# First version of the fused GroupNorm, pooled pair-MLP and bilinear-upsample residual kernel in raw Bass, with a five-slot image ring and hand-placed semaphores

A Trainium2 kernel in raw Bass, reviewed for correctness before it was run.

## The reference

~~~python
import numpy as np
import jax
import jax.numpy as jnp
def _softmax(x, axis=-1):
    return jax.nn.softmax(x, axis=axis)
def _gelu(x):
    return jax.nn.gelu(x, approximate=True)
def _silu(x):
    return jax.nn.silu(x)
def _sigmoid(x):
    return jax.nn.sigmoid(x)
def _layernorm(x, axis=-1, eps=1e-5):
    m = jnp.mean(x, axis=axis, keepdims=True)
    v = jnp.var(x, axis=axis, keepdims=True)
    return (x - m) / jnp.sqrt(v + eps)
def _scatter_add(tgt, idx, src, axis=0):
    return tgt.at[idx].add(src)
def _segment_sum(src, seg, n):
    return jax.ops.segment_sum(src, seg, n)
kernel_name = 'mk_conv_preact_d1_conv_nchw256_9e6bbb'
def setup_inputs(seed: int = 0):
    np.random.seed(seed)
    _w = jnp.asarray
    def _rec_inputs():
        import jax
        import jax.numpy as jnp
        _gk = jax.random.key(seed)
        x = -7.109e-05 + 0.9999 * jax.random.normal(jax.random.fold_in(_gk, 1), (64, 256, 64, 64), jnp.float32)
        return x
    x = _rec_inputs()
    def _L0_conv_setup():
        import jax, jax.numpy as jnp
        import numpy as np
        C = 256
        HID = 256
        key = jax.random.key(seed)
        ks = jax.random.split(key, 7)
        s1 = 1.0 / np.sqrt(2 * C)
        s2 = 1.0 / np.sqrt(HID)
        return {'features': jax.random.normal(ks[0], (64, C, 64, 64), dtype=jnp.float32), 'w1': jax.random.uniform(ks[1], (2 * C, HID), jnp.float32, -s1, s1), 'b1': jax.random.uniform(ks[2], (HID,), jnp.float32, -s1, s1), 'w2': jax.random.uniform(ks[3], (HID, HID), jnp.float32, -s2, s2), 'b2': jax.random.uniform(ks[4], (HID,), jnp.float32, -s2, s2), 'w3': jax.random.uniform(ks[5], (HID, C), jnp.float32, -s2, s2), 'b3': jax.random.uniform(ks[6], (C,), jnp.float32, -s2, s2)}
    _L0_conv_all = _L0_conv_setup()
    _L0_conv_in = {k: v for k, v in _L0_conv_all.items() if k in ('w1', 'b1', 'w2', 'b2', 'w3', 'b3', )}
    del _L0_conv_all
    return {
        "x": x,
        "L0_conv_w1": _L0_conv_in["w1"],
        "L0_conv_b1": _L0_conv_in["b1"],
        "L0_conv_w2": _L0_conv_in["w2"],
        "L0_conv_b2": _L0_conv_in["b2"],
        "L0_conv_w3": _L0_conv_in["w3"],
        "L0_conv_b3": _L0_conv_in["b3"],
    }
def reference(x, L0_conv_w1, L0_conv_b1, L0_conv_w2, L0_conv_b2, L0_conv_w3, L0_conv_b3):
    import jax
    import jax.numpy as jnp
    def _L0_conv_ref(features, w1, b1, w2, b2, w3, b3):
        import jax, jax.numpy as jnp
        import numpy as np
        C = 256
        HID = 256
        B, Cc, H, W = features.shape
        if H > 8 or W > 8:
            fs = features.reshape(B, Cc, 8, H // 8, 8, W // 8).mean(axis=(3, 5))
        else:
            fs = features
        hs, ws = (fs.shape[2], fs.shape[3])
        N = hs * ws
        pad = jnp.pad(fs, ((0, 0), (0, 0), (1, 1), (1, 1)))
        nb = jnp.stack([pad[:, :, ki:ki + hs, kj:kj + ws] for ki in range(3) for kj in range(3)], axis=2)
        nb = nb.reshape(B, Cc, 9, N).transpose(0, 3, 2, 1)
        center = fs.reshape(B, Cc, N).transpose(0, 2, 1)
        pairs = jnp.concatenate([jnp.broadcast_to(center[:, :, None, :], (B, N, 9, Cc)), nb], axis=-1)
        h = jax.nn.relu(jnp.einsum('bnkf,fh->bnkh', pairs, w1) + b1)
        h = jax.nn.relu(jnp.einsum('bnkh,hg->bnkg', h, w2) + b2)
        rel = jnp.einsum('bnkg,gc->bnkc', h, w3) + b3
        agg = rel.mean(axis=2)
        agg = agg.transpose(0, 2, 1).reshape(B, Cc, hs, ws)
        if H != hs or W != ws:
            agg = jax.image.resize(agg, (B, Cc, H, W), method='bilinear')
        return agg
    def _gn(v, G=32, eps=1e-5):
        B_, C_, H_, W_ = v.shape
        g = v.reshape(B_, G, C_ // G, H_, W_)
        m = jnp.mean(g, axis=(2, 3, 4), keepdims=True)
        s = jnp.var(g, axis=(2, 3, 4), keepdims=True)
        return ((g - m) / jnp.sqrt(s + eps)).reshape(v.shape)
    def _ln_c(v, eps=1e-6):
        m = jnp.mean(v, axis=1, keepdims=True)
        s = jnp.var(v, axis=1, keepdims=True)
        return (v - m) / jnp.sqrt(s + eps)
    def _ln_t(v, eps=1e-5):
        m = jnp.mean(v, axis=-1, keepdims=True)
        s = jnp.var(v, axis=-1, keepdims=True)
        return (v - m) / jnp.sqrt(s + eps)
    def _to_tokens(v):
        B_, C_, H_, W_ = v.shape
        return v.reshape(B_, C_, H_ * W_).transpose(0, 2, 1)
    def _from_tokens(t, like):
        B_, C_, H_, W_ = like.shape
        return t.transpose(0, 2, 1).reshape(B_, C_, H_, W_)
    x = x + _L0_conv_ref(_gn(x), L0_conv_w1, L0_conv_b1, L0_conv_w2, L0_conv_b2, L0_conv_w3, L0_conv_b3)
    return x
_drawn_inputs = setup_inputs
def setup_inputs(seed=0):
    import zlib
    import numpy as np
    out = dict(_drawn_inputs(seed))
    spreads = {}
    factors = {'L0_conv_w1': 8.0,
     'L0_conv_b1': 8.0,
     'L0_conv_w2': 7.308,
     'L0_conv_b2': 5.069,
     'L0_conv_w3': 3.109,
     'L0_conv_b3': 3.237}
    for name, (base, spread) in spreads.items():
        noise = np.random.default_rng([zlib.crc32(name.encode()), seed]).standard_normal(out[name].shape)
        drawn = base * np.exp(spread * noise) if base else spread * noise
        out[name] = jnp.asarray(drawn.astype(out[name].dtype))
    for name, factor in factors.items():
        out[name] = (out[name] * factor).astype(out[name].dtype)
    return out
~~~

## The kernel

A first version; none has passed the check yet.

The kernel streams 64 images through a ring of five SBUF slots, so that loads, group statistics, the 8×8-grid pair network and the upsample-and-add of neighbouring images overlap. DVE pools and adds, ACT does shifted squares, ReLUs and PSUM reads, GpSimd does statistics, pair sums and folds, and PE does every product. The upsample is a bf16 matmul against exact bilinear weights, with the small aggregate split into three bf16 parts stacked along the contraction so that fp32 accuracy survives. Monotonic semaphores counted per image order everything, and each engine runs its own loop unrolled by five.

~~~python
from contextlib import ExitStack
import concourse.bass as bass
from concourse import mybir
F32 = mybir.dt.float32
BF16 = mybir.dt.bfloat16
ALU = mybir.AluOpType
ACT = mybir.ActivationFunctionType
AX = mybir.AxisListType
P = 128
RING = 5
GROUPS = 32
EPS = 1e-5
GRID = 8
NB = 9
PARTS = 3
REACH = 5
CHUNK = 1024
def conv_preact_program(nc, x, w1, w2, w3, biases, up_w, group_w, part_w, out):
    B, C, H, W = x.shape
    HID = w2.shape[0]
    CT = C // P
    HT = HID // P
    PIX = H * W
    CELL = H // GRID
    POS = GRID * GRID
    AREA = CELL * CELL
    PAIRS = NB * POS
    HALVES = 2
    KPOS = REACH * GRID
    KUP = PARTS * KPOS
    NCH = PIX // CHUNK
    QN = PAIRS // 2
    SQ = PIX // 2
    PADG = GRID + 2
    assert CT == 2 and HT == 2 and B > RING and (B - 4) % RING == 0 and NCH == 4
    x_v = x.rearrange("b (t p) h w -> b t p (h w)", p=P)
    out_v = out.rearrange("b (t p) h w -> b t p (h w)", p=P)
    with ExitStack() as ctx:
        def sb(name, shape, dt=F32):
            return ctx.enter_context(nc.sbuf_tensor(name, shape, dt))
        def pb(name, shape, dt=F32):
            return ctx.enter_context(nc.psum_tensor(name, shape, dt))
        def sem(name):
            return ctx.enter_context(nc.semaphore(name))
        img = sb("img", [P, RING, CT, PIX])
        w1_sb = sb("w1_sb", [P, 2 * CT, HID])
        w2_sb = sb("w2_sb", [P, HT, HID])
        w3_sb = sb("w3_sb", [P, HT, C])
        bias_sb = sb("bias_sb", [P, HT + HT + CT])
        b1_sb, b2_sb, b3_sb = bias_sb[:, 0:HT], bias_sb[:, HT:2 * HT], bias_sb[:, 2 * HT:]
        up_sb = sb("up_sb", [KUP, PIX], BF16)
        group_sb = sb("group_sb", [P, 2, P])
        part_sb = sb("part_sb", [KUP, 2])
        half_pow = sb("half_pow", [P, CT])
        junk = sb("junk", [P, SQ], BF16)
        block_sum = sb("block_sum", [P, RING, CT, POS])
        chan_sum = sb("chan_sum", [P, RING, CT])
        shift64 = sb("shift64", [P, RING, CT])
        sq_sum = sb("sq_sum", [P, RING, CT, 2])
        moments = sb("moments", [P, 2, CT])
        st = sb("st", [P, 6, CT])
        norm = sb("norm", [P, CT, POS])
        centre = sb("centre", [P, HT, POS])
        neigh = sb("neigh", [P, HT, PADG * PADG])
        h1 = sb("h1", [P, HT, PAIRS])
        h2 = sb("h2", [P, HT, PAIRS])
        fold4 = h1[:, :, 0:4 * POS]
        fold2 = h1[:, :, 4 * POS:6 * POS]
        fold1 = h1[:, :, 6 * POS:7 * POS]
        nb_sum = sb("nb_sum", [P, HT, HALVES, PARTS, KPOS])
        agg = sb("agg", [KUP, HALVES * C])
        high = sb("high", [KUP, HALVES * C], BF16)
        rest = sb("rest", [KUP, HALVES * C])
        mid = sb("mid", [KUP, HALVES * C], BF16)
        stack = sb("stack", [KUP, RING, HALVES * C], BF16)
        up_ps = pb("up_ps", [P, 2, CHUNK])
        l2_ps = pb("l2_ps", [P, 2, 512])
        small_ps = pb("small_ps", [P, 512])
        agg_ps = pb("agg_ps", [P, HALVES * C])
        MOM, SHF, AB = 0, 8, 128
        weights_in = sem("weights_in")
        consts_set = sem("consts_set")
        load_done = [[sem(f"load_done_{s}_{t}") for t in range(CT)] for s in range(RING)]
        store_done = [[sem(f"store_done_{s}_{t}") for t in range(CT)] for s in range(RING)]
        pooled = sem("pooled")
        summed = sem("summed")
        added = sem("added")
        shift_made = sem("shift_made")
        moments_made = sem("moments_made")
        ab_made = sem("ab_made")
        small_read = sem("small_read")
        squared = sem("squared")
        stat_steps = sem("stat_steps")
        pairs_made = sem("pairs_made")
        h1_ready = sem("h1_ready")
        l2_made = sem("l2_made")
        h2_ready = sem("h2_ready")
        fold_steps = sem("fold_steps")
        agg_made = sem("agg_made")
        agg_read = sem("agg_read")
        rest_made = sem("rest_made")
        mid_made = sem("mid_made")
        stack_made = sem("stack_made")
        up_made = sem("up_made")
        STATS, FOLDS = 7, 4
        CH = CT * NCH
        def num(c):
            return c[0] * RING + c[1] if c[0] is not None else c[1]
        def shifted(c, d):
            return (c[0], c[1] + d)
        def slot(c):
            return c[1] % RING
        def landed(c):
            passes = c[1] // RING + 1
            return 16 * (c[0] + passes) if c[0] is not None else 16 * passes
        def steps(eng, step, tail=2):
            for k in range(2):
                step((None, k), k, None)
            with eng.Fori(0, (B - 2 - tail) // RING) as r:
                for k in range(RING):
                    step((r, 2 + k), None, None)
            for k in range(B - tail, B):
                step((None, k), None, B - 1 - k)
        def early(first, d):
            return first is not None and first < d
        def late(last, d):
            return last is not None and last < d
        block = ctx.enter_context(nc.Block())
        @block.sync
        def _(sp):
            def load(c, t):
                sp.dma_start(img[:, slot(c), t, :], x_v[num(c), t]).then_inc(load_done[slot(c)][t], 16)
            load((None, 0), 0)
            load((None, 0), 1)
            n = 0
            for dst, src in (
                (group_sb[:], group_w.rearrange("j p m -> p j m")),
                (w1_sb[:], w1.rearrange("(t p) h -> p t h", p=P)),
                (w2_sb[:], w2.rearrange("(t p) h -> p t h", p=P)),
                (w3_sb[:], w3.rearrange("(t p) h -> p t h", p=P)),
                (bias_sb[:], biases),
                (part_sb[:], part_w),
                (up_sb[:], up_w),
            ):
                sp.dma_start(dst, src).then_inc(weights_in, 16)
                n += 1
            assert n == WEIGHT_DMAS
            for k in (1, 2):
                load((None, k), 0)
                load((None, k), 1)
            def store(c, t):
                sp.wait_ge(added, num(c) * CH + NCH * (t + 1))
                sp.dma_start(out_v[num(c), t], img[:, slot(c), t, :]).then_inc(store_done[slot(c)][t], 16)
            def reload(c, t, first):
                if first is None or first + 3 >= RING:
                    sp.wait_ge(store_done[slot(c)][t], landed(shifted(c, -RING)))
                load(c, t)
            def step(c, first, last):
                if not early(first, 2):
                    store(shifted(c, -2), 1)
                if not late(last, 3):
                    reload(shifted(c, 3), 0, first)
                if not early(first, 1):
                    store(shifted(c, -1), 0)
                if not late(last, 3):
                    reload(shifted(c, 3), 1, first)
            steps(sp, step, tail=2 + RING)
            store((None, B - 2), 1)
            store((None, B - 1), 0)
            store((None, B - 1), 1)
            for k in range(B - RING, B):
                for t in range(CT):
                    sp.wait_ge(store_done[k % RING][t], landed((None, k)))
        @block.vector
        def _(dve):
            def pool_blocks(c, t):
                dve.wait_ge(load_done[slot(c)][t], landed(c))
                nc.vector.tensor_reduce(
                    block_sum[:, slot(c), t, :].rearrange("p (a b) -> p a b", a=GRID),
                    img[:, slot(c), t, :].rearrange("p (a r b s) -> p a b r s", a=GRID, r=CELL, b=GRID),
                    AX.XY, ALU.add).then_inc(pooled, 1)
            def channel_sums(c):
                dve.wait_ge(pooled, num(c) * CT + CT)
                nc.vector.tensor_reduce(chan_sum[:, slot(c), :], block_sum[:, slot(c), :, :],
                                        AX.X, ALU.add).then_inc(summed, 1)
            def add(c, t):
                for q in range(NCH):
                    dve.wait_ge(up_made, num(c) * CH + t * NCH + q + 1)
                    pix = img[:, slot(c), t, q * CHUNK:(q + 1) * CHUNK]
                    nc.vector.scalar_tensor_tensor(out=pix, in0=pix, scalar=b3_sb[:, t:t + 1],
                                                   in1=up_ps[:, q % 2, :], op0=ALU.add,
                                                   op1=ALU.add).then_inc(added, 1)
            nc.vector.memset(half_pow[:], -0.5).then_inc(consts_set, 1)
            nc.vector.memset(neigh[:], 0.0).then_inc(consts_set, 1)
            pool_blocks((None, 0), 0)
            pool_blocks((None, 0), 1)
            channel_sums((None, 0))
            dve.wait_ge(weights_in, 16 * WEIGHT_DMAS)
            def step(c, first, last):
                if not early(first, 2):
                    add(shifted(c, -2), 1)
                if not late(last, 1):
                    pool_blocks(shifted(c, 1), 0)
                if not early(first, 1):
                    add(shifted(c, -1), 0)
                if not late(last, 1):
                    pool_blocks(shifted(c, 1), 1)
                    channel_sums(shifted(c, 1))
            steps(dve, step)
            add((None, B - 2), 1)
            add((None, B - 1), 0)
            add((None, B - 1), 1)
        @block.tensor
        def _(pe):
            def shift(c):
                for t in range(CT):
                    pe.wait_ge(load_done[slot(c)][t], landed(c))
                nc.tensor.matmul(small_ps[:, SHF:SHF + CT], group_sb[:, 0, :], img[:, slot(c), :, 0],
                                 start=True, stop=True).then_inc(shift_made, 1)
            def group_moments(c):
                pe.wait_ge(summed, num(c) + 1)
                pe.wait_ge(squared, num(c) + 1)
                pe.wait_ge(small_read, num(c) * 3 + 1)
                nc.tensor.matmul(small_ps[:, MOM:MOM + CT], group_sb[:, 0, :], chan_sum[:, slot(c), :],
                                 start=True, stop=True)
                for part in range(2):
                    mm = nc.tensor.matmul(small_ps[:, MOM + CT:MOM + 2 * CT], group_sb[:, 1, :],
                                          sq_sum[:, slot(c), :, part], start=(part == 0), stop=(part == 1))
                mm.then_inc(moments_made, 1)
            def first_layer(c):
                pe.wait_ge(stat_steps, num(c) * STATS + STATS)
                pe.wait_ge(small_read, num(c) * 3 + 2)
                for which in range(2):
                    for m in range(HT):
                        col = AB + (which * HT + m) * POS
                        for k in range(CT):
                            mm = nc.tensor.matmul(small_ps[:, col:col + POS],
                                                  w1_sb[:, which * CT + k, m * P:(m + 1) * P],
                                                  norm[:, k, :], start=(k == 0), stop=(k == CT - 1))
                mm.then_inc(ab_made, 1)
            def second_layer(c, q):
                m, n = q // 2, q % 2
                if q == 0:
                    pe.wait_ge(h1_ready, num(c) * HT + HT)
                if q >= 2 or c[0] is not None or c[1] > 0:
                    pe.wait_ge(h2_ready, num(c) * 4 + q - 1)
                for k in range(HT):
                    mm = nc.tensor.matmul(l2_ps[:, n, 0:QN], w2_sb[:, k, m * P:(m + 1) * P],
                                          h1[:, k, n * QN:(n + 1) * QN], start=(k == 0), stop=(k == HT - 1))
                mm.then_inc(l2_made, 1)
            def last_layer(c):
                pe.wait_ge(fold_steps, num(c) * FOLDS + FOLDS)
                if c[0] is not None or c[1] > 0:
                    pe.wait_ge(agg_read, num(c) * 2)
                for half in range(HALVES):
                    for k in range(HT):
                        mm = nc.tensor.matmul(agg_ps[0:KUP, half * C:(half + 1) * C],
                                              nb_sum[:, k, half].rearrange("p a n -> p (a n)"),
                                              w3_sb[:, k, :], start=(k == 0), stop=(k == HT - 1))
                mm.then_inc(agg_made, 1)
            def upsample(c, t, q):
                if t == 0 and q == 0:
                    pe.wait_ge(stack_made, num(c) + 1)
                if c[0] is not None or c[1] > 0 or t * NCH + q >= 2:
                    pe.wait_ge(added, num(c) * CH + t * NCH + q - 1)
                half = q * HALVES // NCH
                for n in range(CHUNK // 512):
                    pix = q * CHUNK + n * 512
                    mm = nc.tensor.matmul(up_ps[:, q % 2, n * 512:(n + 1) * 512],
                                          stack[:, slot(c), half * C + t * P:half * C + (t + 1) * P],
                                          up_sb[:, pix:pix + 512], start=True, stop=True)
                mm.then_inc(up_made, 1)
            pe.wait_ge(weights_in, 16 * WEIGHT_DMAS)
            shift((None, 0))
            def step(c, first, last):
                group_moments(c)
                first_layer(c)
                if not late(last, 1):
                    pe.wait_ge(small_read, num(c) * 3 + 3)
                    shift(shifted(c, 1))
                if not early(first, 2):
                    upsample(shifted(c, -2), 1, 2)
                    upsample(shifted(c, -2), 1, 3)
                prev = shifted(c, -1)
                if not early(first, 1):
                    upsample(prev, 0, 0)
                    upsample(prev, 0, 1)
                second_layer(c, 0)
                second_layer(c, 1)
                if not early(first, 1):
                    upsample(prev, 0, 2)
                second_layer(c, 2)
                if not early(first, 1):
                    upsample(prev, 0, 3)
                second_layer(c, 3)
                last_layer(c)
                if not early(first, 1):
                    upsample(prev, 1, 0)
                    upsample(prev, 1, 1)
            steps(pe, step)
            upsample((None, B - 2), 1, 2)
            upsample((None, B - 2), 1, 3)
            for t in range(CT):
                for q in range(NCH):
                    upsample((None, B - 1), t, q)
        @block.scalar
        def _(act):
            def read_shift(c):
                act.wait_ge(shift_made, num(c) + 1)
                nc.scalar.mul(shift64[:, slot(c), :], small_ps[:, SHF:SHF + CT], -8.0 * AREA * 8.0) \
                    .then_inc(small_read, 1)
            def squares(c, t, part):
                if t == 0 and part == 0:
                    act.wait_ge(small_read, num(c) * 3 + 1)
                if part == 0:
                    act.wait_ge(load_done[slot(c)][t], landed(c))
                ins = nc.scalar.activation(junk[:], img[:, slot(c), t, part * SQ:(part + 1) * SQ], ACT.Square,
                                           bias=shift64[:, slot(c), t:t + 1], scale=-64.0,
                                           accum_out=sq_sum[:, slot(c), t, part:part + 1])
                if t == CT - 1 and part == 1:
                    ins.then_inc(squared, 1)
            def read_moments(c):
                act.wait_ge(moments_made, num(c) + 1)
                if c[0] is not None or c[1] > 0:
                    act.wait_ge(stat_steps, num(c) * STATS)
                nc.scalar.copy(moments[:].rearrange("p a t -> p (a t)"), small_ps[:, MOM:MOM + 2 * CT]) \
                    .then_inc(small_read, 1)
            def read_first_layer(c):
                act.wait_ge(ab_made, num(c) + 1)
                if c[0] is not None or c[1] > 0:
                    act.wait_ge(pairs_made, num(c) * HT)
                inner = neigh[:].rearrange("p m (i j) -> p m i j", i=PADG)[:, :, 1:1 + GRID, 1:1 + GRID]
                nc.scalar.copy(centre[:].rearrange("p m n -> p (m n)"), small_ps[:, AB:AB + HT * POS])
                nc.scalar.copy(inner, small_ps[:, AB + HT * POS:AB + 2 * HT * POS]
                               .rearrange("p (m i j) -> p m i j", m=HT, i=GRID)).then_inc(small_read, 1)
            def relu1(c, m):
                act.wait_ge(pairs_made, num(c) * HT + m + 1)
                nc.scalar.activation(h1[:, m, :], h1[:, m, :], ACT.Relu, bias=b1_sb[:, m:m + 1]) \
                    .then_inc(h1_ready, 1)
            def relu2(c, q):
                m, n = q // 2, q % 2
                act.wait_ge(l2_made, num(c) * 4 + q + 1)
                if q == 0 and (c[0] is not None or c[1] > 0):
                    act.wait_ge(fold_steps, num(c) * FOLDS)
                nc.scalar.activation(h2[:, m, n * QN:(n + 1) * QN], l2_ps[:, n, 0:QN], ACT.Relu,
                                     bias=b2_sb[:, m:m + 1]).then_inc(h2_ready, 1)
            def read_agg(c):
                act.wait_ge(agg_made, num(c) + 1)
                if c[0] is not None or c[1] > 0:
                    act.wait_ge(rest_made, num(c))
                nc.scalar.mul(agg[:], agg_ps[0:KUP, :], 1.0 / NB).then_inc(agg_read, 1)
                nc.scalar.activation(high[:], agg_ps[0:KUP, :], ACT.Copy, scale=part_sb[:, 0:1]) \
                    .then_inc(agg_read, 1)
            def middle_part(c):
                act.wait_ge(rest_made, num(c) + 1)
                if c[0] is not None or c[1] > 0:
                    act.wait_ge(stack_made, num(c))
                nc.scalar.activation(mid[:], rest[:], ACT.Copy, scale=part_sb[:, 1:2]).then_inc(mid_made, 1)
            read_shift((None, 0))
            for t in range(CT):
                for part in range(2):
                    squares((None, 0), t, part)
            act.wait_ge(weights_in, 16 * WEIGHT_DMAS)
            act.wait_ge(consts_set, 2)
            def step(c, first, last):
                nxt = shifted(c, 1)
                more = not late(last, 1)
                read_moments(c)
                read_first_layer(c)
                if more:
                    read_shift(nxt)
                    squares(nxt, 0, 0)
                relu1(c, 0)
                relu1(c, 1)
                for q in range(4):
                    relu2(c, q)
                if more:
                    squares(nxt, 0, 1)
                    squares(nxt, 1, 0)
                read_agg(c)
                if more:
                    squares(nxt, 1, 1)
                middle_part(c)
            steps(act, step)
        @block.gpsimd
        def _(pool):
            def statistics(c):
                done = num(c) * STATS
                neg_mean, second = moments[:, 0, :], moments[:, 1, :]
                delta, delta2, var, var_eps, rstd, bias = (st[:, i, :] for i in range(6))
                pool.wait_ge(small_read, num(c) * 3 + 2)
                nc.gpsimd.tensor_tensor(delta, neg_mean, shift64[:, slot(c), :], ALU.add) \
                    .then_inc(stat_steps, 1)
                pool.wait_ge(stat_steps, done + 1)
                nc.gpsimd.tensor_tensor(delta2, delta, delta, ALU.mult).then_inc(stat_steps, 1)
                pool.wait_ge(stat_steps, done + 2)
                nc.gpsimd.tensor_tensor(var, second, delta2, ALU.subtract).then_inc(stat_steps, 1)
                pool.wait_ge(stat_steps, done + 3)
                nc.gpsimd.tensor_scalar(var_eps, var, 1.0, AREA * AREA * EPS, ALU.mult, ALU.add) \
                    .then_inc(stat_steps, 1)
                pool.wait_ge(stat_steps, done + 4)
                nc.gpsimd.tensor_tensor(rstd, var_eps, half_pow[:], ALU.pow).then_inc(stat_steps, 1)
                pool.wait_ge(stat_steps, done + 5)
                nc.gpsimd.tensor_tensor(bias, neg_mean, rstd, ALU.mult).then_inc(stat_steps, 1)
                pool.wait_ge(stat_steps, done + 6)
                if c[0] is not None or c[1] > 0:
                    pool.wait_ge(ab_made, num(c))
                pool.wait_ge(pooled, num(c) * CT + CT)
                for t in range(CT):
                    ins = nc.gpsimd.tensor_scalar(norm[:, t, :], block_sum[:, slot(c), t, :], rstd[:, t:t + 1],
                                                  bias[:, t:t + 1], ALU.mult, ALU.add)
                ins.then_inc(stat_steps, 1)
            def pair_sums(c):
                pool.wait_ge(small_read, num(c) * 3 + 3)
                if c[0] is not None or c[1] > 0:
                    pool.wait_ge(l2_made, num(c) * 4)
                for m in range(HT):
                    cen = centre[:, m, :]
                    cen3 = bass.AP(cen.tensor, cen.offset, [cen.ap[0], [0, 3], [GRID, GRID], [1, GRID]])
                    for ki in range(3):
                        row = neigh[:, m, ki * PADG:]
                        row3 = bass.AP(row.tensor, row.offset, [row.ap[0], [1, 3], [PADG, GRID], [1, GRID]])
                        dst = h1[:, m, ki * 3 * POS:(ki + 1) * 3 * POS] \
                            .rearrange("p (k i j) -> p k i j", k=3, i=GRID)
                        ins = nc.gpsimd.tensor_tensor(dst, row3, cen3, ALU.add)
                    ins.then_inc(pairs_made, 1)
            def fold(c):
                done = num(c) * FOLDS
                pool.wait_ge(h2_ready, num(c) * 4 + 4)
                nc.gpsimd.tensor_tensor(fold4, h2[:, :, 0:4 * POS], h2[:, :, 4 * POS:8 * POS], ALU.add) \
                    .then_inc(fold_steps, 1)
                pool.wait_ge(fold_steps, done + 1)
                nc.gpsimd.tensor_tensor(fold2, fold4[:, :, 0:2 * POS], fold4[:, :, 2 * POS:], ALU.add) \
                    .then_inc(fold_steps, 1)
                pool.wait_ge(fold_steps, done + 2)
                nc.gpsimd.tensor_tensor(fold1, fold2[:, :, 0:POS], fold2[:, :, POS:], ALU.add) \
                    .then_inc(fold_steps, 1)
                pool.wait_ge(fold_steps, done + 3)
                if c[0] is not None or c[1] > 0:
                    pool.wait_ge(agg_made, num(c))
                for half in range(HALVES):
                    def reached(ap):
                        part = ap[:, :, half * (POS - KPOS):half * (POS - KPOS) + KPOS]
                        return bass.AP(part.tensor, part.offset, [part.ap[0], part.ap[1], [0, PARTS], [1, KPOS]])
                    ins = nc.gpsimd.tensor_tensor(nb_sum[:, :, half], reached(fold1),
                                                  reached(h2[:, :, 8 * POS:]), ALU.add)
                ins.then_inc(fold_steps, 1)
            def rest_part(c):
                pool.wait_ge(agg_read, num(c) * 2 + 2)
                if c[0] is not None or c[1] > 0:
                    pool.wait_ge(mid_made, num(c))
                    pool.wait_ge(stack_made, num(c))
                nc.gpsimd.tensor_tensor(rest[:], agg[:], high[:], ALU.subtract).then_inc(rest_made, 1)
            def stack_parts(c):
                pool.wait_ge(mid_made, num(c) + 1)
                nc.gpsimd.tensor_tensor(stack[:, slot(c), :], rest[:], mid[:], ALU.subtract) \
                    .then_inc(stack_made, 1)
            pool.wait_ge(consts_set, 2)
            def step(c, first, last):
                statistics(c)
                pair_sums(c)
                fold(c)
                rest_part(c)
                stack_parts(c)
            steps(pool, step)
WEIGHT_DMAS = 7
def kernel(x, L0_conv_w1, L0_conv_b1, L0_conv_w2, L0_conv_b2, L0_conv_w3, L0_conv_b3):
    import numpy as np
    import concourse.bacc as bacc
    from concourse.bass_utils import run_bass_kernel_spmd
    B, C, H, W = x.shape
    taps = np.zeros((GRID, H), np.float32)
    for o in range(H):
        centre = (o + 0.5) * GRID / H - 0.5
        low = int(np.floor(centre))
        for j, weight in ((low, low + 1 - centre), (low + 1, centre - low)):
            taps[min(max(j, 0), GRID - 1), o] += weight
    up_w = np.zeros((PARTS, REACH * GRID, H, W), np.float32)
    for half, first in ((0, 0), (1, GRID - REACH)):
        rows = slice(half * H // 2, (half + 1) * H // 2)
        for i in range(REACH):
            for j in range(GRID):
                up_w[:, i * GRID + j, rows] = taps[first + i, rows, None] * taps[j, None, :]
    up_w = up_w.reshape(PARTS * REACH * GRID, H * W).astype("bfloat16")
    per_group = C // GROUPS
    same = np.kron(np.eye(P // per_group), np.ones((per_group, per_group)))
    group_w = np.stack([-64.0 * same, same]).astype(np.float32) / np.float32(per_group * H * W)
    part = np.repeat(np.arange(PARTS), REACH * GRID)
    part_w = np.stack([(part >= 1) / NB, part >= 2], axis=1).astype(np.float32)
    biases = np.concatenate([np.asarray(b).reshape(-1, P).T for b in (L0_conv_b1, L0_conv_b2, L0_conv_b3)], axis=1)
    ins = {"x": x, "w1": L0_conv_w1, "w2": L0_conv_w2, "w3": L0_conv_w3, "biases": biases, "up_w": up_w, "group_w": group_w, "part_w": part_w}
    nc = bacc.Bacc("TRN2", target_bir_lowering=False, num_devices=1)
    arrays = {f"{k}_dram": np.ascontiguousarray(v) for k, v in ins.items()}
    args = [nc.dram_tensor(k, v.shape, mybir.dt.from_np(v.dtype), kind="ExternalInput").ap()
            for k, v in arrays.items()]
    args.append(nc.dram_tensor("out_dram", (B, C, H, W), F32, kind="ExternalOutput").ap())
    conv_preact_program(nc, *args)
    return run_bass_kernel_spmd(nc, [arrays], core_ids=[0]).results[0]["out_dram"]
~~~

## The check

The check is the build for the chip, then a run in the instruction-level simulator with its race detector on. The run must end, and the outputs must be finite and agree with the reference within bounds. The ways it can end:

A. it passes
B. a data race: two accesses to the same memory (SBUF, PSUM or DRAM) that nothing orders, a PSUM bank conflict among them
C. a semaphore race: a wait that different increments can meet, or an increment or clear that is not ordered with a wait and can change what the wait sees
D. deadlock or hang: instructions wait on each other for ever, whether the build finds the cycle, the simulator stops, or the run times out
E. NaN or inf turns up in an output or on the way
F. wrong values: finite, but they differ from the reference by more than the check allows
G. a read of memory that was never written or still holds another tile's data, or an access out of bounds
H. the build refuses the kernel: no space, an operand or instruction that the hardware rules do not allow, or a check of the builder such as low-precision accumulation
I. the chip stops the program with an error

## The review, before the run

**Space.** `img` takes 163,840 bytes per partition and all the tensors together 212,392. The Trainium skill's SBUF page gives about 208 KiB usable (212,992). Rounding the small tensors to 32 bytes gives 212,544, so it fits with under 500 bytes spare. PSUM is 4+2+1+1 = 8 banks, exactly full. There are about 45 semaphores.

**Loops.** Four engines run steps 0–1, 12×5, then 62–63. SP uses `tail=2 + RING`, so 11×5 and then 57–63, which keeps `reload` at or below image 63. `landed` agrees between its two forms: image 5r+k gives 16·(r+1), and image 55 gives 192 after 12 stores. The reload of image 5 waits for image 0's store of the same half, issued earlier on SP.

**img.** `add(c)` waits on `up_made`. That follows `stack_made`, hence `first_layer`, hence `squared` and `summed`. So the shift read, pooling and squares of that slot are finished before the in-place write. The store waits on `added` and the reload on `store_done`.

**small_ps (one bank, PE and ACT).** ACT increments `small_read` in the fixed order shift 3c+1, moments 3c+2, first layer 3c+3. PE waits for 3c+1, 3c+2 and 3c+3 before its next write to the bank. No PE write can overlap an ACT read.

**l2_ps.** `num(c) * 4 + q - 1` is exactly the ReLU that last read bank q%2: for q=0 that is 4c−1, the previous image's q=2.

**up_ps.** Upsample index u waits for `added >= u-1`, the add of u−2 in the same buffer. PE issues the indices in strict order across steps. `agg_ps` waits on `agg_read` 2c, which covers both ACT reads.

**h1 and its fold aliases.** The folds start after `h2_ready` 4c+4, so PE has read all of h1. The next `pair_sums` waits on `l2_made`. It also waits on `small_read`, which follows `read_agg`, `last_layer` and fold step 4.

**Other buffers.** `h2`, `nb_sum`, `agg`, `high`, `rest`, `mid`, `norm`, `moments`, `centre` and `neigh` each have a matching reuse wait. `stack` is safe over five slots because its next write follows a later PE product. GpSimd's dependent arithmetic waits on its own `stat_steps` (7 per image) and `fold_steps` (4 per image).

**Cycles.** PE's step c needs ACT, DVE and Pool work from step c−1, plus ACT, DVE and Pool work of step c that depends only on earlier PE products. `add(c-2,1)` needs upsample chunks 2 and 3. PE issues them after `shift(c+1)`, whose load SP issued two steps earlier. No cycle was found.

**Numerics.** The shift is −64·S/32768·(−4096) = 64·mean of pixel 0. `second - delta2` is 4096·var, eps is scaled by 4096, and `rstd` then absorbs the 1/64 of the block sum. Tap products are at most 256/256, exact in bf16. Rows 0–31 reach grid rows 0–4 and rows 32–63 reach 3–7, matching REACH=5. Clamped edge taps sum to 1, as in the reference, so adding b3 after the resize is right. The three parts are bf16(agg), bf16(agg−high) and bf16(rest−mid), which add back correctly.

**Reads of unset memory.** The `neigh` border is zeroed and waited for through `consts_set`. The largest row index is 20+2+77 = 99. Partitions 120–127 of `agg_ps` and columns past 288 of `l2_ps` are never read.

**Operands.** DVE takes one PSUM input per instruction, GpSimd takes none, and each matmul output stays within a bank. Patterns have at most four free dimensions.

**Least trust.** ACT writes `junk[:]` in consecutive `squares` with no wait between them. This is write after write on one engine, nothing reads it, and the Trainium skill's TensorE page describes ACT as strict FIFO, so it should be accepted. Next come the thin SBUF margin, `ALU.pow` in a GpSimd `tensor_tensor`, and `ACT.Copy` with a pointer scale, which are build questions.

Chances: A 0.71, B 0.08, C 0.02, D 0.03, E 0.02, F 0.04, G 0.02, H 0.07, I 0.01.

Forecast: A.

## The result

The version failed with a data race.

~~~text
RaceCondition: Single-core race (core 0)
WRITE(junk) without proper synchronization with prior op WRITE(junk) which is Activation instruction #2, but this WRITE is only synchronized with Activation instructions through #1.
Prior Instruction I-1480 : ACT Activation wait:S[load_done_0_0]>=16 out=[dt.bfloat16@junk_set:[[2048, 128], [1, 2048]], dt.float32@sq_sum_set:[[20, 128], [1, 1]]] in=[dt.float32@img_set:[[40960, 128], [1, 2048]], dt.float32@shift64_set:[[10, 128], [1, 1]], -64, 0] func=ActivationFunctionType.Square 
Current Instruction I-1481 : ACT Activation out=[dt.bfloat16@junk_set:[[2048, 128], [1, 2048]], dt.float32@sq_sum_set+1:[[20, 128], [1, 1]]] in=[dt.float32@img_set+2048:[[40960, 128], [1, 2048]], dt.float32@shift64_set:[[10, 128], [1, 1]], -64, 0] func=ActivationFunctionType.Square 
~~~

## The repair

A later version passed the same check. Against the failing version:

~~~diff
--- before.py
+++ after.py
@@ -52,6 +52,7 @@
         group_sb = sb("group_sb", [P, 2, P])
         part_sb = sb("part_sb", [KUP, 2])
         half_pow = sb("half_pow", [P, CT])
+        eps64 = sb("eps64", [P, CT])
         junk = sb("junk", [P, SQ], BF16)
         block_sum = sb("block_sum", [P, RING, CT, POS])
         chan_sum = sb("chan_sum", [P, RING, CT])
@@ -102,7 +103,7 @@
         mid_made = sem("mid_made")
         stack_made = sem("stack_made")
         up_made = sem("up_made")
-        STATS, FOLDS = 7, 4
+        STATS, FOLDS = 8, 4
         CH = CT * NCH
         def num(c):
             return c[0] * RING + c[1] if c[0] is not None else c[1]
@@ -191,6 +192,7 @@
                                                    in1=up_ps[:, q % 2, :], op0=ALU.add,
                                                    op1=ALU.add).then_inc(added, 1)
             nc.vector.memset(half_pow[:], -0.5).then_inc(consts_set, 1)
+            nc.vector.memset(eps64[:], AREA * AREA * EPS).then_inc(consts_set, 1)
             nc.vector.memset(neigh[:], 0.0).then_inc(consts_set, 1)
             pool_blocks((None, 0), 0)
             pool_blocks((None, 0), 1)
@@ -219,7 +221,7 @@
                                  start=True, stop=True).then_inc(shift_made, 1)
             def group_moments(c):
                 pe.wait_ge(summed, num(c) + 1)
-                pe.wait_ge(squared, num(c) + 1)
+                pe.wait_ge(squared, num(c) * 4 + 4)
                 pe.wait_ge(small_read, num(c) * 3 + 1)
                 nc.tensor.matmul(small_ps[:, MOM:MOM + CT], group_sb[:, 0, :], chan_sum[:, slot(c), :],
                                  start=True, stop=True)
@@ -314,11 +316,12 @@
                     act.wait_ge(small_read, num(c) * 3 + 1)
                 if part == 0:
                     act.wait_ge(load_done[slot(c)][t], landed(c))
-                ins = nc.scalar.activation(junk[:], img[:, slot(c), t, part * SQ:(part + 1) * SQ], ACT.Square,
+                if t or part or c[0] is not None or c[1] > 0:
+                    act.wait_ge(squared, num(c) * 4 + t * 2 + part)
+                nc.scalar.activation(junk[:], img[:, slot(c), t, part * SQ:(part + 1) * SQ], ACT.Square,
                                            bias=shift64[:, slot(c), t:t + 1], scale=-64.0,
-                                           accum_out=sq_sum[:, slot(c), t, part:part + 1])
-                if t == CT - 1 and part == 1:
-                    ins.then_inc(squared, 1)
+                                           accum_out=sq_sum[:, slot(c), t, part:part + 1]) \
+                    .then_inc(squared, 1)
             def read_moments(c):
                 act.wait_ge(moments_made, num(c) + 1)
                 if c[0] is not None or c[1] > 0:
@@ -361,7 +364,7 @@
                 for part in range(2):
                     squares((None, 0), t, part)
             act.wait_ge(weights_in, 16 * WEIGHT_DMAS)
-            act.wait_ge(consts_set, 2)
+            act.wait_ge(consts_set, 3)
             def step(c, first, last):
                 nxt = shifted(c, 1)
                 more = not late(last, 1)
@@ -384,6 +387,8 @@
             steps(act, step)
         @block.gpsimd
         def _(pool):
+            def per_block(v):
+                return bass.AP(v.tensor, v.offset, [v.ap[0], v.ap[1], [0, POS]])
             def statistics(c):
                 done = num(c) * STATS
                 neg_mean, second = moments[:, 0, :], moments[:, 1, :]
@@ -396,7 +401,7 @@
                 pool.wait_ge(stat_steps, done + 2)
                 nc.gpsimd.tensor_tensor(var, second, delta2, ALU.subtract).then_inc(stat_steps, 1)
                 pool.wait_ge(stat_steps, done + 3)
-                nc.gpsimd.tensor_scalar(var_eps, var, 1.0, AREA * AREA * EPS, ALU.mult, ALU.add) \
+                nc.gpsimd.tensor_tensor(var_eps, var, eps64[:], ALU.add) \
                     .then_inc(stat_steps, 1)
                 pool.wait_ge(stat_steps, done + 4)
                 nc.gpsimd.tensor_tensor(rstd, var_eps, half_pow[:], ALU.pow).then_inc(stat_steps, 1)
@@ -406,10 +411,10 @@
                 if c[0] is not None or c[1] > 0:
                     pool.wait_ge(ab_made, num(c))
                 pool.wait_ge(pooled, num(c) * CT + CT)
-                for t in range(CT):
-                    ins = nc.gpsimd.tensor_scalar(norm[:, t, :], block_sum[:, slot(c), t, :], rstd[:, t:t + 1],
-                                                  bias[:, t:t + 1], ALU.mult, ALU.add)
-                ins.then_inc(stat_steps, 1)
+                nc.gpsimd.tensor_tensor(norm[:], block_sum[:, slot(c)], per_block(rstd), ALU.mult) \
+                    .then_inc(stat_steps, 1)
+                pool.wait_ge(stat_steps, done + 7)
+                nc.gpsimd.tensor_tensor(norm[:], norm[:], per_block(bias), ALU.add).then_inc(stat_steps, 1)
             def pair_sums(c):
                 pool.wait_ge(small_read, num(c) * 3 + 3)
                 if c[0] is not None or c[1] > 0:
@@ -455,7 +460,7 @@
                 pool.wait_ge(mid_made, num(c) + 1)
                 nc.gpsimd.tensor_tensor(stack[:, slot(c), :], rest[:], mid[:], ALU.subtract) \
                     .then_inc(stack_made, 1)
-            pool.wait_ge(consts_set, 2)
+            pool.wait_ge(consts_set, 3)
             def step(c, first, last):
                 statistics(c)
                 pair_sums(c)
~~~

## Which parts matter

Each of these was run through the same check:

- only the part of the repair at lines 55 to 55 (from `junk = sb("junk", [P, SQ], BF16)`) of the failing version: failed with a data race, as before
- only the part of the repair at lines 222 to 321 (from `pe.wait_ge(squared, num(c) + 1)`) of the failing version: passed the check
- only the part of the repair at lines 364 to 364 (from `act.wait_ge(consts_set, 2)`) of the failing version: failed with a data race, as before

## Why

All four `squares` calls of an image write the same scratch tile: `nc.scalar.activation(junk[:], img[:, slot(c), t, part * SQ:(part + 1) * SQ], ACT.Square,`. Only the fourth signals completion, under `if t == CT - 1 and part == 1:`. In image 0, nothing between the calls waits for the earlier write.

The message can be counted out for image 0. ACT's first engine instruction is the `mul` in `read_shift((None, 0))`, which increments `small_read`. The second is `squares` with t=0, part=0. Before it, ACT executes `act.wait_ge(small_read, num(c) * 3 + 1)`, that is `small_read >= 1`, and a wait for `load_done_0_0 >= 16`. The next call, t=0, part=1, meets neither `if` and carries no wait.

So ACT has waited for its own work only through #1, while the write to `junk` by #2 (I-1480) may still be in flight when I-1481 writes the same bytes. The operands confirm the pair: both name `junk_set:[[2048, 128], [1, 2048]]`, and the second reads `img_set+2048` and writes `sq_sum_set+1`. The `sq_sum` columns differ, so `junk` alone collides.

By the code, the other two back-to-back pairs of image 0 have the same gap. A `load_done` wait orders a call against a DMA, not against the previous Activation.

In the steady steps the calls are spread out:
- From (0,0) to (0,1) there is a chain through `relu1`, `h1_ready`, `second_layer`, `l2_made` and `relu2`'s wait.
- From (0,1) to (1,0) there is only a load wait.
- From (1,0) to (1,1), `read_agg` waits for `agg_made`. That rests on `relu2` work issued before (1,0), so it does not cover (1,0).
- Into the next image's (0,0), the `small_read` wait covers everything before that image's `read_shift`.

The run stopped at the first race, so the later ones are read from the code and not run.

The repair that matters is the part at lines 222 to 321, which passed alone. Every `squares` now ends in `.then_inc(squared, 1)`. Each call after the first waits `act.wait_ge(squared, num(c) * 4 + t * 2 + part)`, the number of squares issued before it. PE's wait becomes `pe.wait_ge(squared, num(c) * 4 + 4)` to match four increments per image. Each write to `junk` is now ordered after the completion of the one before.

This is real ordering, not a suppressed check. It protects no value in `junk`, because no instruction reads that tile.

The rest of the diff has nothing to do with the race: `eps64`, `STATS` going from 7 to 8, the `consts_set` counts of 3, and the change from `tensor_scalar` to `tensor_tensor` on GpSimd. The part at line 55 alone and the part at line 364 alone each failed as before, and the 222 to 321 part passed without any of them.

PE's old wait on the last call's increment alone was probably not a fault. `read_first_layer` keeps the same form in the version that passed: the copy to `centre` has no increment and relies on the next copy's. Separate `junk` tiles for the four calls were not run; by the review's space count, three more tiles of 4,096 bytes per partition would not fit. The evidence does not show what the added waits cost in time.

## On a chip

Probably only the checker objects: the two instructions can overlap, since the Trainium skill's ScalarE page measures back-to-back ACTIVATEs overlapping by about 93 ns, but the code never reads `junk` and the sums go to separate `sq_sum` columns. No output would change whichever write landed last; this rests on the code, and no chip run is shown.

## The review in hindsight

The review found the place and dismissed it. It named `junk` as the least trusted spot, then argued: "This is write after write on one engine, nothing reads it", appealed to strict FIFO, and concluded "so it should be accepted". It gave B 0.08 and forecast A.

Two things were assumed unchecked. FIFO issue was taken to mean that one Activation has completed before the next writes. Harmlessness to the output was taken to mean acceptance, although the race detector asks only whether an order exists between two accesses to the same memory.

The code did not rely on program order for read after write on one engine. GpSimd waits on its own `stat_steps` and `fold_steps` after each dependent step, and DVE waits on its own `pooled` before `channel_sums`. Listing ACT's self-waits between the first two `squares` calls would have found none, against a full overlap on `junk[:]`.

The build doubts it raised (space, `ALU.pow`, `ACT.Copy` with a pointer scale) were closed by the run of the 222 to 321 part, which passed with those lines in place.

## What to carry to other kernels

In hand-synchronised code, treat a scratch output that nobody reads like any other buffer: check that two ACT writes to it have a completion wait, direct or through other engines, or an explicit drain between them, because the race detector asks for one of these however harmless the value. Program order on ACT was not accepted as that order here. When increments are added to supply that order, rescale every other wait on the same semaphore, as `num(c) + 1` became `num(c) * 4 + 4` here.
